# Decoder layer: squared-score causal attention, context mixing, quantised convolutional feed-forward

A Trainium2 kernel in raw Bass, and a series of changes to it. Each change is traced through the code, then its result is given.

Each batch goes through a first norm, query, key and value products, squared causal attention over 16 heads in four groups of five score pieces, a context mixing stage, and a feed-forward part with quantised weights, a three-tap convolution and SiLU. In `iteration(b, ahead, behind)` the attention of batch b runs beside the preparation of batch b + 1 and the feed-forward part of batch b - 1. SP issues the DMAs, PE fills the PSUM tensors `M` and `FB`, ScalarE and VectorE empty them, and GpSimd does the masks, the powers and some elementwise work. Buffers such as `hs`, `cv`, `gl` and `A` have two halves that are used in turn. The engines are ordered against each other by counting semaphores: `wait(eng, named, b, n)` asks for the semaphore's per-batch total times b, plus n.

## The inputs

The reference program's inputs, by name, type and shape:

~~~text
x: float32 [8, 512, 256]
ctx_1024: float32 [8, 512, 256]
L0_attn_Wq: float32 [256, 256]
L0_attn_Wk: float32 [256, 256]
L0_attn_Wv: float32 [256, 256]
L0_attn_Wo: float32 [256, 256]
L0_ffn_w1: float32 [1024, 256]
L0_ffn_conv_w: float32 [1024, 1, 3]
L0_ffn_conv_b: float32 [1024]
L0_ffn_w2: float32 [256, 1024]
~~~

## The kernel

This version passes the check below.

~~~python
import concourse.bass as bass
from concourse import mybir
from contextlib import ExitStack
def decoder_layer(nc, x, ctx_rows, ctx_cols, w_qk, w_v, w_o, w_up, conv_w, conv_b, w_down, out):
    fp32 = mybir.dt.float32
    bf16 = mybir.dt.bfloat16
    ALU = mybir.AluOpType
    ACT = mybir.ActivationFunctionType
    AX = mybir.AxisListType
    B, L, D = x.shape
    F = w_up.shape[1]
    P = 128
    T = L // P
    KD = D // P
    NF = F // P
    HEADS, HD = 16, 16
    GROUP = 4
    GROUPS = HEADS // GROUP
    HALF = HEADS // 2
    BANK = 512
    QSCALE = float(HD) ** -0.5
    LN_EPS = 1e-5
    DEN_EPS = 1e-5
    CLIP = 1e-5
    MAGIC = 12582912.0
    PIECES = GROUP + 1
    NP = GROUPS * PIECES
    TILE_AT = [0, 640, None, 512]
    TILE2_AT = GROUP * 1024
    Q_PART = [0, 0, 1, 1, 0, 2, 1, 2]
    K_PART = [0, 1, 0, 1, 2, 0, 2, 1]
    NG = len(Q_PART)
    with ExitStack() as stack:
        def sb(name, shape, dt=fp32):
            return stack.enter_context(nc.sbuf_tensor(name, shape, dt))
        def sem(name):
            return stack.enter_context(nc.semaphore(name))
        ident = sb("ident", [P, P])
        identb = sb("identb", [P, P], bf16)
        ones = sb("ones", [P, P])
        neg_half = sb("neg_half", [P, T])
        wqk = sb("wqk", [P, KD, 2 * D])
        wv = sb("wv", [P, KD, D])
        wo = sb("wo", [P, KD, D])
        w_up_q = sb("w_up_q", [P, KD, F], bf16)
        w_dn_q = sb("w_dn_q", [P, NF, D], bf16)
        cw = sb("cw", [P, NF, 3])
        cb = sb("cb", [P, NF])
        wsum = sb("wsum", [P, 2])
        wmean = sb("wmean", [P, 2])
        wscale = sb("wscale", [P, 2])
        x_in = sb("x_in", [P, T, D])
        tok = sb("tok", [P, T, D])
        norm1T = sb("norm1T", [P, KD, L])
        parts = [sb(f"part_{n}", [P, 4, L], bf16) for n in ("high", "mid", "low")]
        rest = sb("rest", [P, 2, L])
        Qs = sb("Qs", [P, HALF, 2, L], bf16)
        Ks = sb("Ks", [P, HALF, 2, L], bf16)
        V1 = sb("V1", [P, T, HEADS, 32])
        st1, mv1, ve1, rs1 = sb("st1", [P, T, 6]), sb("mv1", [P, T, 2]), sb("ve1", [P, T]), sb("rs1", [P, T])
        x_res = sb("x_res", [P, T, D])
        A = sb("A", [P, 2, GROUP * 1280])
        oT = sb("oT", [P, GROUPS, L])
        gT = oT
        den = sb("den", [P, T, HEADS])
        rden = sb("rden", [P, T, HEADS])
        rowT = sb("rowT", [P, KD, L])
        x1 = sb("x1", [P, T, D])
        x2 = sb("x2", [P, T, D])
        ctxT = sb("ctxT", [P, KD, L])
        ctxR = sb("ctxR", [P, T, D])
        gl = sb("gl", [P, 2, L])
        st2, mv2, ve2, rs2 = sb("st2", [P, T, 6]), sb("mv2", [P, T, 2]), sb("ve2", [P, T]), sb("rs2", [P, T])
        xn3 = sb("xn3", [P, T, D])
        xq = sb("xq", [P, T, D], bf16)
        xqT = sb("xqT", [P, KD, L], bf16)
        sB = sb("sB", [P, L])
        hs = sb("hs", [P, 2, L + 2])
        cv = sb("cv", [P, 2, L])
        act_out = sb("act_out", [P, NF, L])
        w_raw = act_out[:, :, :].rearrange("p f t -> p (f t)")
        am = sb("am", [P, L])
        s2B = sB
        hq = sb("hq", [P, NF, L], bf16)
        st3, mv3, ve3, rs3 = sb("st3", [P, T, 6]), sb("mv3", [P, T, 2]), sb("ve3", [P, T]), sb("rs3", [P, T])
        mx3, sc3, sdq = sb("mx3", [P, T]), sb("sc3", [P, T]), sb("sdq", [P, T])
        mx4, sc4, sdq4 = sb("mx4", [P, T]), sb("sc4", [P, T]), sb("sdq4", [P, T])
        M = stack.enter_context(nc.psum_tensor("M", [P, 6, BANK], fp32))
        FB = stack.enter_context(nc.psum_tensor("FB", [P, 2, BANK], fp32))
        per = {}
        def psem(name, n):
            s = sem(name)
            per[name] = n
            return name, s
        w_qkv_loaded = sem("w_qkv_loaded")
        w_rest_loaded = sem("w_rest_loaded")
        waited = sem("waited")
        raw_loaded = sem("raw_loaded")
        consts_ready = sem("consts_ready")
        setup_dve = sem("setup_dve")
        wsum_ready = sem("wsum_ready")
        wtotal_ready = sem("wtotal_ready")
        weights_quantised = sem("weights_quantised")
        x_in_loaded = psem("x_in_loaded", 16)
        var1_ready = psem("var1_ready", 1)
        rstd1_ready = psem("rstd1_ready", 1)
        xn1_ready = psem("xn1_ready", 1)
        xn1T_in_psum = psem("xn1T_in_psum", KD)
        xn1T_ready = psem("xn1T_ready", KD)
        qk_in_psum = psem("qk_in_psum", 4)
        high_ready = psem("high_ready", 4)
        rest_ready = psem("rest_ready", 4)
        mid_ready = psem("mid_ready", 2)
        low_ready = psem("low_ready", 2)
        spread = psem("spread", 2 * NG * 16)
        v_in_psum = psem("v_in_psum", 2)
        v_ready = psem("v_ready", 2)
        pre_chain = psem("pre_chain", 2)
        x_res_ready = psem("x_res_ready", 16)
        ctx_loaded = psem("ctx_loaded", 32)
        scores_ready = psem("scores_ready", NP)
        squared = psem("squared", NP)
        masked = psem("masked", 3 * GROUPS)
        values_summed = psem("values_summed", GROUPS)
        oT_ready = psem("oT_ready", GROUPS)
        o_in_psum = psem("o_in_psum", T)
        o_normed = psem("o_normed", 1)
        onT_in_psum = psem("onT_in_psum", KD)
        onT_ready = psem("onT_ready", KD)
        wo_in_psum = psem("wo_in_psum", 2)
        x1_ready = psem("x1_ready", 2)
        var2_ready = psem("var2_ready", 1)
        rstd2_ready = psem("rstd2_ready", 1)
        xn2_ready = psem("xn2_ready", 1)
        xn2T_in_psum = psem("xn2T_in_psum", KD)
        xn2T_ready = psem("xn2T_ready", KD)
        h1_in_psum = psem("h1_in_psum", T)
        gelu_ready = psem("gelu_ready", T)
        gated = psem("gated", T)
        mix_in_psum = psem("mix_in_psum", 2)
        x2_ready = psem("x2_ready", 2)
        main_chain = psem("main_chain", 4)
        var3_ready = psem("var3_ready", 1)
        rstd3_ready = psem("rstd3_ready", 1)
        xq_ready = psem("xq_ready", 1)
        xqT_in_psum = psem("xqT_in_psum", 1)
        xqT_ready = psem("xqT_ready", 1)
        s_in_psum = psem("s_in_psum", 1)
        sB_ready = psem("sB_ready", 1)
        up_in_psum = psem("up_in_psum", NF)
        hs_ready = psem("hs_ready", NF)
        centre_ready = psem("centre_ready", NF)
        conv_ready = psem("conv_ready", NF)
        silu_ready = psem("silu_ready", NF)
        am_ready = psem("am_ready", 1)
        amT_in_psum = psem("amT_in_psum", 1)
        s2_ready = psem("s2_ready", 1)
        s2_in_psum = psem("s2_in_psum", 1)
        s2B_ready = psem("s2B_ready", 1)
        scaled = psem("scaled", NF)
        hq_ready = psem("hq_ready", NF // 2)
        down_in_psum = psem("down_in_psum", 2)
        out_ready = psem("out_ready", 1)
        rows_free = psem("rows_free", 16)
        ffn_chain = psem("ffn_chain", 10 + NF)
        hidden_chain = psem("hidden_chain", 5)
        def wait(eng, named, b, n):
            value = per[named[0]] * b + n
            if isinstance(value, int) and value <= 0:
                return
            eng.wait_ge(named[1], value)
        def settle(eng):
            eng.sem_inc(waited, 1)
        class Chain:
            def __init__(self, eng, named, b):
                self.eng, self.named, self.b, self.n = eng, named, b, 0
            def link(self, ins):
                self.n += 1
                ins.then_inc(self.named[1], 1)
                wait(self.eng, self.named, self.b, self.n)
            def end(self):
                assert self.n == per[self.named[0]], (self.named[0], self.n)
        def rows(dram, b):
            return dram[bass.ds(b, 1), :, :].rearrange("o (t p) d -> p (o t) d", p=P)
        block = stack.enter_context(nc.Block())
        @block.sync
        def _(sp):
            def load_x(b):
                wait(sp, xn1_ready, b, 0)
                settle(sp)
                wait(sp, x_res_ready, b, 0)
                settle(sp)
                sp.dma_start(x_in[:, :, :], rows(x, b)).then_inc(x_in_loaded[1], 16)
            def copy_x(b):
                wait(sp, x_in_loaded, b, 16)
                wait(sp, x1_ready, b, 0)
                sp.dma_start(x_res[:, :, :], x_in[:, :, :]).then_inc(x_res_ready[1], 16)
            def load_ctx(b):
                wait(sp, mix_in_psum, b, 0)
                settle(sp)
                sp.dma_start(ctxT[:, :, :], ctx_cols[bass.ds(b, 1), :, :].rearrange(
                    "o (k p) t -> p (o k) t", p=P)).then_inc(ctx_loaded[1], 16)
                sp.dma_start(ctxR[:, :, :], rows(ctx_rows, b)).then_inc(ctx_loaded[1], 16)
            def spread_side(b, side):
                dst, which = ((Qs, Q_PART), (Ks, K_PART))[side]
                wait(sp, scores_ready, b, 0)
                settle(sp)
                for part, ready, n in ((0, high_ready, 2), (1, mid_ready, 1), (2, low_ready, 1)):
                    wait(sp, ready, b, n * (side + 1))
                    for g in range(NG):
                        if which[g] == part:
                            sp.dma_start(dst[16 * g:16 * g + 16, :, :, :].rearrange("d h m t -> d (h m t)"),
                                         parts[part][:, 2 * side:2 * side + 2, :].rearrange("p m t -> p (m t)")
                                         ).then_inc(spread[1], 16)
            def store(b):
                wait(sp, out_ready, b, 1)
                settle(sp)
                sp.dma_start(rows(out, b), xn3[:, :, :]).then_inc(rows_free[1], 16)
            def iteration(b, ahead, behind):
                if ahead:
                    load_x(b + 1)
                load_ctx(b)
                if ahead:
                    spread_side(b + 1, 0)
                    copy_x(b + 1)
                    spread_side(b + 1, 1)
                if behind:
                    store(b - 1)
            sp.sem_inc(rows_free[1], 16)
            load_x(0)
            sp.dma_start(wqk[:, :, :], w_qk.rearrange("(k p) n -> p k n", p=P)).then_inc(w_qkv_loaded, 16)
            sp.dma_start(wv[:, :, :], w_v.rearrange("(k p) n -> p k n", p=P)).then_inc(w_qkv_loaded, 16)
            copy_x(0)
            spread_side(0, 0)
            sp.dma_start(wo[:, :, :], w_o.rearrange("(k p) n -> p k n", p=P)).then_inc(w_rest_loaded, 16)
            spread_side(0, 1)
            sp.dma_start(cw[:, :, :], conv_w).then_inc(w_rest_loaded, 16)
            sp.dma_start(cb[:, :], conv_b).then_inc(w_rest_loaded, 16)
            sp.dma_start(w_raw[:, 0:KD * F].rearrange("p (k n) -> p k n", k=KD),
                         w_up.rearrange("(k p) n -> p k n", p=P)).then_inc(raw_loaded, 16)
            sp.dma_start(w_raw[:, KD * F:2 * KD * F].rearrange("p (f n) -> p f n", f=NF),
                         w_down.rearrange("(f p) n -> p f n", p=P)).then_inc(raw_loaded, 16)
            iteration(0, True, False)
            with sp.Fori(1, B - 1) as b:
                iteration(b, True, True)
            iteration(B - 1, False, True)
            store(B - 1)
            sp.wait_ge(rows_free[1], 16 * B + 16)
        @block.gpsimd
        def _(pool):
            def rstd(b, var_ready, ve, rs, ready):
                wait(pool, var_ready, b, 1)
                pool.tensor_tensor(rs[:, :], ve[:, :], neg_half[:, :], ALU.pow).then_inc(ready[1], 1)
            def mask(b, g):
                a = A[:, g % 2, :]
                wait(pool, squared, b, PIECES * g + GROUP)
                settle(pool)
                first = a[:, 0:TILE2_AT].rearrange("p (h n) -> p h n", h=GROUP)[:, :, 0:P]
                pool.affine_select(out=first, in_=first, compare_op=ALU.is_ge, fill=0.0, base=0,
                                   pattern=[[0, GROUP], [1, P]], channel_multiplier=-1).then_inc(masked[1], 1)
                pair = a[:, 0:TILE2_AT].rearrange("p (h n) -> p h n", h=GROUP)[:, :, TILE_AT[3]:TILE_AT[3] + 2 * P]\
                    .rearrange("p h (j c) -> p h j c", j=2)
                pool.affine_select(out=pair, in_=pair, compare_op=ALU.is_ge, fill=0.0, base=0,
                                   pattern=[[0, GROUP], [0, 2], [1, P]], channel_multiplier=-1).then_inc(masked[1], 1)
                wait(pool, squared, b, PIECES * g + PIECES)
                settle(pool)
                second = a[:, TILE2_AT:TILE2_AT + 1024].rearrange("p (h n) -> p h n", h=GROUP)[:, :, 0:P]
                pool.affine_select(out=second, in_=second, compare_op=ALU.is_ge, fill=0.0, base=0,
                                   pattern=[[0, GROUP], [1, P]], channel_multiplier=-1).then_inc(masked[1], 1)
            def low_part(b, side):
                wait(pool, rest_ready, b, 2 * side + 2)
                wait(pool, mid_ready, b, side + 1)
                pool.tensor_tensor(parts[2][:, 2 * side:2 * side + 2, :], rest[:, :, :],
                                   parts[1][:, 2 * side:2 * side + 2, :], ALU.subtract).then_inc(low_ready[1], 1)
            def scale_hidden(b, f0, f1):
                wait(pool, s2B_ready, b, 1)
                for f in range(f0, f1):
                    pool.tensor_tensor(act_out[:, f, :], act_out[:, f, :], s2B[:, :], ALU.mult)\
                        .then_inc(scaled[1], 1)
            def iteration(b, ahead, behind):
                if behind:
                    rstd(b - 1, var3_ready, ve3, rs3, rstd3_ready)
                if ahead:
                    rstd(b + 1, var1_ready, ve1, rs1, rstd1_ready)
                for g in range(GROUPS):
                    mask(b, g)
                if ahead:
                    low_part(b + 1, 0)
                rstd(b, var2_ready, ve2, rs2, rstd2_ready)
                if ahead:
                    low_part(b + 1, 1)
                if behind:
                    scale_hidden(b - 1, 0, NF)
            pool.memset(ident[:, :], 0.0).then_inc(consts_ready, 1)
            pool.memset(ones[:, :], 1.0).then_inc(consts_ready, 1)
            pool.memset(neg_half[:, :], -0.5).then_inc(consts_ready, 1)
            pool.wait_ge(consts_ready, 3)
            pool.affine_select(out=ident[:, :], in_=ident[:, :], compare_op=ALU.not_equal, fill=1.0,
                               base=0, pattern=[[-1, P]], channel_multiplier=1).then_inc(consts_ready, 1)
            pool.memset(V1[:, :, :, HD:32], 0.0).then_inc(consts_ready, 1)
            pool.wait_ge(consts_ready, 5)
            pool.memset(V1[:, :, :, HD:HD + 1], 1.0).then_inc(consts_ready, 1)
            pool.memset(hs[:, :, 0:1], 0.0).then_inc(consts_ready, 1)
            pool.memset(hs[:, :, L + 1:L + 2], 0.0).then_inc(consts_ready, 1)
            rstd(0, var1_ready, ve1, rs1, rstd1_ready)
            low_part(0, 0)
            low_part(0, 1)
            iteration(0, True, False)
            with pool.Fori(1, B - 1) as b:
                iteration(b, True, True)
            iteration(B - 1, False, True)
            rstd(B - 1, var3_ready, ve3, rs3, rstd3_ready)
            scale_hidden(B - 1, 0, NF)
        @block.scalar
        def _(act):
            def copy_out(dst, src, ready):
                act.activation(dst, src, ACT.Copy).then_inc(ready[1], 1)
            def xn1T_copy(b):
                for k in range(KD):
                    wait(act, xn1T_in_psum, b, k + 1)
                    copy_out(norm1T[:, k, :], M[:, 4 + k, :], xn1T_ready)
            def high_part(b, m):
                wait(act, qk_in_psum, b, m + 1)
                if m % 2 == 0:
                    wait(act, spread, b, 0)
                copy_out(parts[0][:, m, :], M[:, 4 + m % 2, :], high_ready)
            def v_copy(b):
                for j in range(2):
                    wait(act, v_in_psum, b, j + 1)
                    copy_out(V1[:, 2 * j:2 * j + 2, :, 0:HD],
                             M[:, j, :].rearrange("p (t h d) -> p t h d", t=2, h=HEADS), v_ready)
            def square(b, g, n):
                p = PIECES * g + n
                wait(act, scores_ready, b, p + 1)
                if n == 0:
                    wait(act, values_summed, b, g - 1)
                act.activation(A[:, g % 2, n * 1024:(n + 1) * 1024],
                               M[:, 2 * (p % 2):2 * (p % 2) + 2, :].rearrange("p a n -> p (a n)"),
                               ACT.Square, scale=QSCALE).then_inc(squared[1], 1)
            def oT_copy(b, g):
                wait(act, values_summed, b, g + 1)
                if g == 0:
                    wait(act, mix_in_psum, b, 0)
                copy_out(oT[:, g, :], M[:, 4 + g % 2, :], oT_ready)
            def rowT_copy(b, in_psum, bank, ready):
                for k in range(KD):
                    wait(act, in_psum, b, k + 1)
                    copy_out(rowT[:, k, :], M[:, bank + k, :], ready)
            def gelu(b):
                for f in range(T):
                    wait(act, h1_in_psum, b, f + 1)
                    wait(act, gated, b, f - 1)
                    act.activation(gl[:, f % 2, :], M[:, (0, 1, 4, 5)[f], :], ACT.Gelu).then_inc(gelu_ready[1], 1)
            def xqT_copy(b):
                wait(act, xqT_in_psum, b, 1)
                copy_out(xqT[:, :, :].rearrange("p k t -> p (k t)"), FB[:, 0, :].bitcast(bf16), xqT_ready)
                wait(act, s_in_psum, b, 1)
                copy_out(sB[:, :], FB[:, 1, :], sB_ready)
            def centre_tap(b, f):
                wait(act, hs_ready, b, f + 1)
                if f >= 2:
                    wait(act, silu_ready, b, f - 1)
                act.activation(cv[:, f % 2, :], hs[:, f % 2, 1:L + 1], ACT.Identity,
                               scale=cw[:, f, 1:2], bias=cb[:, f:f + 1]).then_inc(centre_ready[1], 1)
            def silu(b, f):
                wait(act, conv_ready, b, f + 1)
                act.activation(act_out[:, f, :], cv[:, f % 2, :], ACT.Silu).then_inc(silu_ready[1], 1)
            def s2B_copy(b):
                wait(act, s2_in_psum, b, 1)
                copy_out(s2B[:, :], FB[:, 1, :], s2B_ready)
            def squares(b, g, n0=0, n1=PIECES):
                for n in range(n0, n1):
                    square(b, g, n)
            def attention(b, behind):
                squares(b, 0)
                squares(b, 1)
                if behind:
                    xqT_copy(b - 1)
                squares(b, 2, 0, 1)
                if behind:
                    centre_tap(b - 1, 0)
                squares(b, 2, 1, 2)
                if behind:
                    centre_tap(b - 1, 1)
                    silu(b - 1, 0)
                squares(b, 2, 2, 4)
                oT_copy(b, 0)
                squares(b, 2, 4)
                if behind:
                    centre_tap(b - 1, 2)
                    silu(b - 1, 1)
                squares(b, 3, 0, 1)
                if behind:
                    centre_tap(b - 1, 3)
                    silu(b - 1, 2)
                squares(b, 3, 1, 2)
                if behind:
                    centre_tap(b - 1, 4)
                    silu(b - 1, 3)
                squares(b, 3, 2, 3)
                oT_copy(b, 1)
                squares(b, 3, 3)
                if behind:
                    centre_tap(b - 1, 5)
                    silu(b - 1, 4)
                oT_copy(b, 2)
                if behind:
                    centre_tap(b - 1, 6)
                    silu(b - 1, 5)
                oT_copy(b, 3)
                if behind:
                    centre_tap(b - 1, 7)
                    silu(b - 1, 6)
                    silu(b - 1, 7)
            def iteration(b, ahead, behind):
                attention(b, behind)
                if ahead:
                    xn1T_copy(b + 1)
                    high_part(b + 1, 0)
                    high_part(b + 1, 1)
                rowT_copy(b, onT_in_psum, 0, onT_ready)
                if behind:
                    s2B_copy(b - 1)
                if ahead:
                    high_part(b + 1, 2)
                    high_part(b + 1, 3)
                    v_copy(b + 1)
                rowT_copy(b, xn2T_in_psum, 2, xn2T_ready)
                gelu(b)
            xn1T_copy(0)
            for m in range(4):
                high_part(0, m)
            v_copy(0)
            iteration(0, True, False)
            with act.Fori(1, B - 1) as b:
                iteration(b, True, True)
            iteration(B - 1, False, True)
            xqT_copy(B - 1)
            for f in range(NF):
                centre_tap(B - 1, f)
                if f >= 1:
                    silu(B - 1, f - 1)
            silu(B - 1, NF - 1)
            s2B_copy(B - 1)
        @block.vector
        def _(dve):
            def norm_stats(chain, src, st, mv, ve, var_ready):
                for t in range(T):
                    ins = dve.bn_stats(st[:, t, :], src[:, t, :])
                chain.link(ins)
                settle(dve)
                for t in range(T):
                    ins = dve.bn_aggr(mv[:, t, :], st[:, t, :])
                chain.link(ins)
                dve.tensor_scalar(ve[:, :], mv[:, :, 1], LN_EPS, None, ALU.add).then_inc(var_ready[1], 1)
            def norm_apply(dst, src, mv, rs):
                for t in range(T):
                    ins = dve.tensor_scalar(dst[:, t, :], src[:, t, :], mv[:, t, 0:1], rs[:, t:t + 1],
                                            ALU.subtract, ALU.mult)
                return ins
            def pre_stats(b):
                wait(dve, x_in_loaded, b, 16)
                chain = Chain(dve, pre_chain, b)
                norm_stats(chain, x_in, st1, mv1, ve1, var1_ready)
                chain.end()
            def pre_norm(b):
                wait(dve, rstd1_ready, b, 1)
                wait(dve, xn2T_in_psum, b, -KD)
                norm_apply(tok, x_in, mv1, rs1).then_inc(xn1_ready[1], 1)
            def split(b, side):
                for j in range(2):
                    m = 2 * side + j
                    wait(dve, high_ready, b, m + 1)
                    wait(dve, low_ready, b, side)
                    dve.tensor_tensor(rest[:, j, :], M[:, 4 + j, :], parts[0][:, m, :], ALU.subtract)\
                        .then_inc(rest_ready[1], 1)
                wait(dve, rest_ready, b, 2 * side + 2)
                dve.tensor_copy(parts[1][:, 2 * side:2 * side + 2, :], rest[:, :, :]).then_inc(mid_ready[1], 1)
            def normalise(b, chain, ahead):
                wait(dve, o_in_psum, b, T)
                z = M[:, 0:T, :].rearrange("p t (h n) -> p t h n", n=32)[:, :, :, HD]
                chain.link(dve.tensor_scalar(den[:, :, :], z, DEN_EPS, None, ALU.add))
                chain.link(dve.reciprocal(rden[:, :, :], den[:, :, :]))
                if ahead:
                    wait(dve, xn1T_in_psum, b + 1, KD)
                for t in range(T):
                    ins = dve.tensor_tensor(
                        tok[:, t, :].rearrange("p (h d) -> p h d", h=HEADS),
                        M[:, t, :].rearrange("p (h n) -> p h n", n=32)[:, :, 0:HD],
                        rden[:, t, :].unsqueeze(2).to_broadcast([P, HEADS, HD]), ALU.mult)
                ins.then_inc(o_normed[1], 1)
            def add_attention(b):
                wait(dve, x_res_ready, b, 16)
                for j in range(2):
                    wait(dve, wo_in_psum, b, j + 1)
                    dve.tensor_tensor(x1[:, 2 * j:2 * j + 2, :].rearrange("p t d -> p (t d)"), M[:, 2 + j, :],
                                      x_res[:, 2 * j:2 * j + 2, :].rearrange("p t d -> p (t d)"), ALU.add)\
                        .then_inc(x1_ready[1], 1)
            def norm2(b, chain):
                wait(dve, x1_ready, b, 2)
                norm_stats(chain, x1, st2, mv2, ve2, var2_ready)
                wait(dve, rstd2_ready, b, 1)
                wait(dve, onT_in_psum, b, KD)
                norm_apply(tok, x1, mv2, rs2).then_inc(xn2_ready[1], 1)
            def gate(b):
                for f in range(T):
                    wait(dve, gelu_ready, b, f + 1)
                    dve.tensor_tensor(gT[:, f, :], M[:, (0, 1, 4, 5)[f], :], gl[:, f % 2, :], ALU.mult)\
                        .then_inc(gated[1], 1)
            def add_mix(b):
                wait(dve, out_ready, b, 0)
                for j in range(2):
                    wait(dve, mix_in_psum, b, j + 1)
                    dve.tensor_tensor(x2[:, 2 * j:2 * j + 2, :].rearrange("p t d -> p (t d)"), M[:, 2 + j, :],
                                      x1[:, 2 * j:2 * j + 2, :].rearrange("p t d -> p (t d)"), ALU.add)\
                        .then_inc(x2_ready[1], 1)
            def ffn_stats(b, chain):
                wait(dve, x2_ready, b, 2)
                norm_stats(chain, x2, st3, mv3, ve3, var3_ready)
            def scales(chain, mx, sc, sd, w):
                chain.link(dve.tensor_scalar(mx[:, :], mx[:, :], CLIP, None, ALU.max))
                chain.link(dve.reciprocal(sc[:, :], mx[:, :]))
                chain.link(dve.tensor_scalar(sc[:, :], sc[:, :], 127.0, None, ALU.mult))
                chain.link(dve.reciprocal(sd[:, :], sc[:, :]))
                return dve.tensor_scalar(sd[:, :], sd[:, :], wmean[:, w:w + 1], None, ALU.mult)
            def quantise(b, chain):
                wait(dve, rstd3_ready, b, 1)
                wait(dve, rows_free, b, 16)
                chain.link(norm_apply(xn3, x2, mv3, rs3))
                chain.link(dve.tensor_reduce(mx3[:, :], xn3[:, :, :], AX.X, ALU.max, apply_absolute_value=True))
                chain.link(scales(chain, mx3, sc3, sdq, 0))
                for t in range(T):
                    ins = dve.tensor_scalar(xn3[:, t, :], xn3[:, t, :], sc3[:, t:t + 1], MAGIC, ALU.mult, ALU.add)
                chain.link(ins)
                dve.tensor_scalar(xq[:, :, :], xn3[:, :, :], -MAGIC, None, ALU.add).then_inc(xq_ready[1], 1)
            def up_scaled(b, f):
                wait(dve, up_in_psum, b, f + 1)
                if f == 0:
                    wait(dve, sB_ready, b, 1)
                if f >= 2:
                    wait(dve, conv_ready, b, f - 1)
                dve.tensor_tensor(hs[:, f % 2, 1:L + 1], FB[:, f % 2, :], sB[:, :], ALU.mult)\
                    .then_inc(hs_ready[1], 1)
            def side_taps(b, f, chain):
                wait(dve, centre_ready, b, f + 1)
                chain.link(dve.scalar_tensor_tensor(out=cv[:, f % 2, :], in0=hs[:, f % 2, 0:L], scalar=cw[:, f, 0:1],
                                                    in1=cv[:, f % 2, :], op0=ALU.mult, op1=ALU.add))
                dve.scalar_tensor_tensor(out=cv[:, f % 2, :], in0=hs[:, f % 2, 2:L + 2], scalar=cw[:, f, 2:3],
                                         in1=cv[:, f % 2, :], op0=ALU.mult, op1=ALU.add)\
                    .then_inc(conv_ready[1], 1)
            def ffn_conv(b, chain):
                for f in range(NF):
                    up_scaled(b, f)
                    if f >= 1:
                        side_taps(b, f - 1, chain)
                side_taps(b, NF - 1, chain)
            def hidden_max(b):
                wait(dve, silu_ready, b, NF)
                dve.tensor_reduce(am[:, :], act_out[:, :, :].rearrange("p f t -> p t f"), AX.X, ALU.max,
                                  apply_absolute_value=True).then_inc(am_ready[1], 1)
            def hidden_scales(b):
                wait(dve, amT_in_psum, b, 1)
                chain = Chain(dve, hidden_chain, b)
                chain.link(dve.tensor_reduce(mx4[:, :], FB[:, 0, :].rearrange("p (t n) -> p t n", t=T), AX.X, ALU.max))
                scales(chain, mx4, sc4, sdq4, 1).then_inc(s2_ready[1], 1)
                chain.end()
            def hidden_round(b):
                for j in range(NF // 2):
                    wait(dve, scaled, b, 2 * j + 2)
                    dve.tensor_scalar(hq[:, 2 * j:2 * j + 2, :], act_out[:, 2 * j:2 * j + 2, :], MAGIC, -MAGIC,
                                      ALU.add, ALU.add).then_inc(hq_ready[1], 1)
            def finish(b):
                for t in range(T):
                    if t % 2 == 0:
                        wait(dve, down_in_psum, b, t // 2 + 1)
                    ins = dve.scalar_tensor_tensor(out=xn3[:, t, :], in0=FB[:, t // 2, (t % 2) * D:(t % 2 + 1) * D],
                                                   scalar=sdq4[:, t:t + 1], in1=x2[:, t, :],
                                                   op0=ALU.mult, op1=ALU.add)
                ins.then_inc(out_ready[1], 1)
            def quantise_weights():
                n = [0]
                def link(ins):
                    n[0] += 1
                    ins.then_inc(setup_dve, 1)
                    dve.wait_ge(setup_dve, n[0])
                dve.wait_ge(raw_loaded, 32)
                dve.tensor_reduce(wsum[:, 0:1], w_raw[:, 0:KD * F], AX.X, ALU.add, apply_absolute_value=True)
                dve.tensor_reduce(wsum[:, 1:2], w_raw[:, KD * F:2 * KD * F], AX.X, ALU.add,
                                  apply_absolute_value=True).then_inc(wsum_ready, 1)
                dve.wait_ge(wtotal_ready, 1)
                link(dve.tensor_scalar(wmean[:, :], FB[:, 0, 0:2], 1.0 / (D * F), CLIP, ALU.mult, ALU.max))
                link(dve.reciprocal(wscale[:, :], wmean[:, :]))
                for w, q in enumerate((w_up_q[:, :, :].rearrange("p k n -> p (k n)"),
                                       w_dn_q[:, :, :].rearrange("p f n -> p (f n)"))):
                    raw = w_raw[:, w * KD * F:(w + 1) * KD * F]
                    link(dve.tensor_scalar(raw, raw, wscale[:, w:w + 1], MAGIC, ALU.mult, ALU.add))
                    link(dve.tensor_scalar(raw, raw, -MAGIC, 1.0, ALU.add, ALU.min))
                    dve.tensor_scalar(q, raw, -1.0, None, ALU.max).then_inc(weights_quantised, 1)
            def iteration(b, ahead, behind):
                main = Chain(dve, main_chain, b)
                if behind:
                    ffn = Chain(dve, ffn_chain, b - 1)
                    ffn_stats(b - 1, ffn)
                if ahead:
                    pre_stats(b + 1)
                if behind:
                    quantise(b - 1, ffn)
                if ahead:
                    pre_norm(b + 1)
                if behind:
                    ffn_conv(b - 1, ffn)
                    ffn.end()
                    hidden_max(b - 1)
                elif ahead:
                    quantise_weights()
                normalise(b, main, ahead)
                if ahead:
                    split(b + 1, 0)
                if behind:
                    hidden_scales(b - 1)
                add_attention(b)
                norm2(b, main)
                main.end()
                if ahead:
                    split(b + 1, 1)
                gate(b)
                if behind:
                    hidden_round(b - 1)
                    finish(b - 1)
                add_mix(b)
            dve.wait_ge(consts_ready, 8)
            dve.tensor_copy(identb[:, :], ident[:, :]).then_inc(consts_ready, 1)
            pre_stats(0)
            pre_norm(0)
            split(0, 0)
            split(0, 1)
            dve.wait_ge(w_rest_loaded, 16 * 3)
            iteration(0, True, False)
            with dve.Fori(1, B - 1) as b:
                iteration(b, True, True)
            iteration(B - 1, False, True)
            last = B - 1
            ffn = Chain(dve, ffn_chain, last)
            ffn_stats(last, ffn)
            quantise(last, ffn)
            ffn_conv(last, ffn)
            ffn.end()
            hidden_max(last)
            hidden_scales(last)
            hidden_round(last)
            finish(last)
        @block.tensor
        def _(pe):
            def transpose_rows(src, bank, in_psum):
                for k in range(KD):
                    for t in range(T):
                        ins = pe.transpose(M[:, bank + k, t * P:(t + 1) * P], src[:, t, k * P:(k + 1) * P], ident[:, :])
                    ins.then_inc(in_psum[1], 1)
            def product(dst, pairs):
                for n, (lhsT, rhs) in enumerate(pairs):
                    ins = pe.matmul(dst, lhsT, rhs, start=(n == 0), stop=(n == len(pairs) - 1))
                return ins
            def xn1T(b):
                wait(pe, xn1_ready, b, 1)
                wait(pe, oT_ready, b, 0)
                transpose_rows(tok, 4, xn1T_in_psum)
            def qk(b, m):
                wait(pe, xn1T_ready, b, KD)
                wait(pe, rest_ready, b, m - 1)
                product(M[:, 4 + m % 2, :], [(wqk[:, k, m * P:(m + 1) * P], norm1T[:, k, :]) for k in range(KD)])\
                    .then_inc(qk_in_psum[1], 1)
            def v(b):
                wait(pe, onT_ready, b, 0)
                for j in range(2):
                    for t in (2 * j, 2 * j + 1):
                        ins = product(M[:, j, (t % 2) * D:(t % 2 + 1) * D],
                                      [(norm1T[:, k, t * P:(t + 1) * P], wv[:, k, :]) for k in range(KD)])
                    ins.then_inc(v_in_psum[1], 1)
            def scores(b, g):
                for n in range(PIECES):
                    p = PIECES * g + n
                    if p == 0:
                        wait(pe, spread, b, per["spread"])
                        wait(pe, v_ready, b, 2)
                        wait(pe, gated, b, 0)
                    elif p == 1:
                        wait(pe, x2_ready, b, 0)
                    else:
                        wait(pe, squared, b, p - 1)
                    lo = 2 * (p % 2)
                    if n < GROUP:
                        h = GROUP * g + n
                        q, k = Qs[:, h % HALF, h // HALF, :], Ks[:, h % HALF, h // HALF, :]
                        for j in (0, 1, 3):
                            at = TILE_AT[j]
                            ins = pe.matmul(M[:, lo + at // BANK, at % BANK:at % BANK + L - j * P],
                                            k[:, j * P:(j + 1) * P], q[:, j * P:L], start=True, stop=True)
                    else:
                        for a in range(GROUP):
                            h = GROUP * g + a
                            q, k = Qs[:, h % HALF, h // HALF, :], Ks[:, h % HALF, h // HALF, :]
                            at = a * 256
                            ins = pe.matmul(M[:, lo + at // BANK, at % BANK:at % BANK + 256],
                                            k[:, 2 * P:3 * P], q[:, 2 * P:L], start=True, stop=True)
                    ins.then_inc(scores_ready[1], 1)
            def values(b, g):
                wait(pe, masked, b, 3 * g + 3)
                if g < 2:
                    wait(pe, gated, b, 0)
                    wait(pe, rest_ready, b, 4)
                    wait(pe, v_ready, b, 2)
                else:
                    wait(pe, oT_ready, b, g - 1)
                for j in range(T):
                    for a in range(GROUP):
                        at = a * 1024 + TILE_AT[j] if j != 2 else TILE2_AT + a * 256
                        ins = pe.matmul(M[32 * a:32 * a + 32, 4 + g % 2, j * P:L], V1[:, j, GROUP * g + a, :],
                                        A[:, g % 2, at:at + L - j * P], start=(j == 0), stop=(j == T - 1))
                ins.then_inc(values_summed[1], 1)
            def o_rows(b):
                wait(pe, squared, b, NP)
                wait(pe, oT_ready, b, GROUPS)
                for t in range(T):
                    for g in range(GROUPS):
                        ins = pe.transpose(M[:, t, g * P:(g + 1) * P], oT[:, g, t * P:(t + 1) * P], ident[:, :])
                    ins.then_inc(o_in_psum[1], 1)
            def onT(b):
                wait(pe, o_normed, b, 1)
                transpose_rows(tok, 0, onT_in_psum)
            def token_product(bank, lhs, rhs, n, in_psum):
                for j in range(2):
                    for t in (2 * j, 2 * j + 1):
                        ins = product(M[:, bank + j, (t % 2) * D:(t % 2 + 1) * D],
                                      [(lhs[:, k, t * P:(t + 1) * P], rhs[:, k, :]) for k in range(n)])
                    ins.then_inc(in_psum[1], 1)
            def wo_product(b):
                wait(pe, onT_ready, b, KD)
                token_product(2, rowT, wo, KD, wo_in_psum)
            def xn2T(b):
                wait(pe, xn2_ready, b, 1)
                transpose_rows(tok, 2, xn2T_in_psum)
            def context_up(b, ahead):
                wait(pe, ctx_loaded, b, 32)
                wait(pe, xn2T_ready, b, KD)
                for f, bank in enumerate((0, 1, 4, 5)):
                    if f == 0 and ahead:
                        wait(pe, v_ready, b + 1, 2)
                    if f == 2 and ahead:
                        wait(pe, rest_ready, b + 1, 4)
                    product(M[:, bank, :], [(ctxT[:, k, f * P:(f + 1) * P], rowT[:, k, :]) for k in range(KD)])\
                        .then_inc(h1_in_psum[1], 1)
            def context_down(b):
                wait(pe, gated, b, T)
                token_product(2, gT, ctxR, T, mix_in_psum)
            def xqT_and_scales(b):
                wait(pe, xq_ready, b, 1)
                xqT_ps = FB[:, 0, :].bitcast(bf16)
                for k in range(KD):
                    for t in range(T):
                        ins = pe.transpose(xqT_ps[:, k * L + t * P:k * L + (t + 1) * P],
                                           xq[:, t, k * P:(k + 1) * P], identb[:, :])
                ins.then_inc(xqT_in_psum[1], 1)
                spread_scales(sdq).then_inc(s_in_psum[1], 1)
            def spread_scales(s):
                for t in range(T):
                    ins = pe.transpose(FB[:, 1, t * P:(t + 1) * P], s[:, t:t + 1].to_broadcast([P, P]), ident[:, :])
                return ins
            def ffn_up(b, f):
                if f == 0:
                    wait(pe, xqT_ready, b, 1)
                if f == 1:
                    wait(pe, sB_ready, b, 1)
                if f >= 2:
                    wait(pe, hs_ready, b, f - 1)
                product(FB[:, f % 2, :], [(w_up_q[:, k, f * P:(f + 1) * P], xqT[:, k, :]) for k in range(KD)])\
                    .then_inc(up_in_psum[1], 1)
            def hidden_max_rows(b):
                wait(pe, am_ready, b, 1)
                wait(pe, hs_ready, b, NF)
                for t in range(T):
                    ins = pe.transpose(FB[:, 0, t * P:(t + 1) * P], am[:, t * P:(t + 1) * P], ident[:, :])
                ins.then_inc(amT_in_psum[1], 1)
            def hidden_scales(b):
                wait(pe, s2_ready, b, 1)
                spread_scales(sc4).then_inc(s2_in_psum[1], 1)
            def ffn_down(b):
                wait(pe, s2B_ready, b, 1)
                wait(pe, hq_ready, b, NF // 2)
                for j in range(2):
                    for t in (2 * j, 2 * j + 1):
                        ins = product(FB[:, j, (t % 2) * D:(t % 2 + 1) * D],
                                      [(hq[:, f, t * P:(t + 1) * P], w_dn_q[:, f, :]) for f in range(NF)])
                    ins.then_inc(down_in_psum[1], 1)
            def weights_total():
                pe.wait_ge(wsum_ready, 1)
                pe.matmul(FB[:, 0, 0:2], ones[:, :], wsum[:, :], start=True, stop=True).then_inc(wtotal_ready, 1)
            def attention(b, behind):
                ups = iter(range(NF if behind else 0))
                def up(n):
                    for _ in range(n):
                        f = next(ups, None)
                        if f is not None:
                            ffn_up(b - 1, f)
                scores(b, 0)
                scores(b, 1)
                if behind:
                    xqT_and_scales(b - 1)
                values(b, 0)
                up(2)
                scores(b, 2)
                up(1)
                values(b, 1)
                up(2)
                scores(b, 3)
                up(1)
                values(b, 2)
                up(1)
                values(b, 3)
                up(1)
                if not behind:
                    weights_total()
            def iteration(b, ahead, behind):
                attention(b, behind)
                o_rows(b)
                if ahead:
                    xn1T(b + 1)
                    qk(b + 1, 0)
                    qk(b + 1, 1)
                onT(b)
                wo_product(b)
                if behind:
                    hidden_max_rows(b - 1)
                if ahead:
                    qk(b + 1, 2)
                    qk(b + 1, 3)
                if behind:
                    hidden_scales(b - 1)
                if ahead:
                    v(b + 1)
                xn2T(b)
                context_up(b, ahead)
                if behind:
                    ffn_down(b - 1)
                context_down(b)
            pe.wait_ge(consts_ready, 9)
            pe.wait_ge(w_qkv_loaded, 16 * 2)
            xn1T(0)
            for m in range(4):
                qk(0, m)
            v(0)
            pe.wait_ge(w_rest_loaded, 16 * 3)
            iteration(0, True, False)
            pe.wait_ge(weights_quantised, 2)
            with pe.Fori(1, B - 1) as b:
                iteration(b, True, True)
            iteration(B - 1, False, True)
            xqT_and_scales(B - 1)
            for f in range(NF):
                ffn_up(B - 1, f)
            hidden_max_rows(B - 1)
            hidden_scales(B - 1)
            ffn_down(B - 1)
def kernel(**inputs):
    import numpy as np
    import concourse.bacc as bacc
    from concourse.bass_utils import run_bass_kernel_spmd
    a = {n: np.asarray(v) for n, v in inputs.items()}
    D = a["x"].shape[2]
    H = 16
    P = 128
    def dims_outside_heads(w):
        return w.reshape(D, 2, H // 2, D // H).transpose(0, 1, 3, 2).reshape(D, D)
    conv_w = a["L0_ffn_conv_w"]
    arrays = {
        "x": a["x"],
        "ctx_rows": a["ctx_1024"],
        "ctx_cols": a["ctx_1024"].transpose(0, 2, 1),
        "w_qk": np.concatenate([dims_outside_heads(a["L0_attn_Wq"]), dims_outside_heads(a["L0_attn_Wk"])], axis=1),
        "w_v": a["L0_attn_Wv"],
        "w_o": a["L0_attn_Wo"],
        "w_up": a["L0_ffn_w1"].T,
        "conv_w": conv_w.reshape(-1, P, 3).transpose(1, 0, 2),
        "conv_b": a["L0_ffn_conv_b"].reshape(-1, P).T,
        "w_down": a["L0_ffn_w2"].T,
    }
    arrays = {n: np.ascontiguousarray(v) for n, v in arrays.items()}
    nc = bacc.Bacc("TRN2", target_bir_lowering=False, num_devices=1)
    args = [nc.dram_tensor(n, v.shape, mybir.dt.from_np(v.dtype), kind="ExternalInput").ap()
            for n, v in arrays.items()]
    out = nc.dram_tensor("out", a["x"].shape, mybir.dt.from_np(a["x"].dtype), kind="ExternalOutput").ap()
    decoder_layer(nc, *args, out)
    return run_bass_kernel_spmd(nc, [arrays], core_ids=[0]).results[0]["out"]
~~~

## The check

Each version is built for the chip and then run in the instruction-level simulator with its race detector on. The run must end, and the outputs must be finite and agree with the reference within bounds. A version can fail by a data race (a PSUM bank conflict among them), a semaphore race, a deadlock, NaN or inf, wrong values, a read of memory that it has not written, or a refusal by the build. The simulator fills memory that was never written with NaN and refuses most reads of bytes that still belong to an earlier tile.

## Change 1, to the kernel above

~~~diff
--- before.py
+++ after.py
@@ -161,7 +161,7 @@
         hq_ready = psem("hq_ready", NF // 2)
         down_in_psum = psem("down_in_psum", 2)
         out_ready = psem("out_ready", 1)
-        rows_free = psem("rows_free", 16)
+        out_stored = psem("out_stored", 16)
         ffn_chain = psem("ffn_chain", 10 + NF)
         hidden_chain = psem("hidden_chain", 5)
         def wait(eng, named, b, n):
@@ -187,7 +187,6 @@
         def _(sp):
             def load_x(b):
                 wait(sp, xn1_ready, b, 0)
-                settle(sp)
                 wait(sp, x_res_ready, b, 0)
                 settle(sp)
                 sp.dma_start(x_in[:, :, :], rows(x, b)).then_inc(x_in_loaded[1], 16)
@@ -215,7 +214,7 @@
             def store(b):
                 wait(sp, out_ready, b, 1)
                 settle(sp)
-                sp.dma_start(rows(out, b), xn3[:, :, :]).then_inc(rows_free[1], 16)
+                sp.dma_start(rows(out, b), xn3[:, :, :]).then_inc(out_stored[1], 16)
             def iteration(b, ahead, behind):
                 if ahead:
                     load_x(b + 1)
@@ -226,7 +225,6 @@
                     spread_side(b + 1, 1)
                 if behind:
                     store(b - 1)
-            sp.sem_inc(rows_free[1], 16)
             load_x(0)
             sp.dma_start(wqk[:, :, :], w_qk.rearrange("(k p) n -> p k n", p=P)).then_inc(w_qkv_loaded, 16)
             sp.dma_start(wv[:, :, :], w_v.rearrange("(k p) n -> p k n", p=P)).then_inc(w_qkv_loaded, 16)
@@ -245,7 +243,7 @@
                 iteration(b, True, True)
             iteration(B - 1, False, True)
             store(B - 1)
-            sp.wait_ge(rows_free[1], 16 * B + 16)
+            sp.wait_ge(out_stored[1], 16 * B)
         @block.gpsimd
         def _(pool):
             def rstd(b, var_ready, ve, rs, ready):
@@ -358,8 +356,6 @@
                 copy_out(sB[:, :], FB[:, 1, :], sB_ready)
             def centre_tap(b, f):
                 wait(act, hs_ready, b, f + 1)
-                if f >= 2:
-                    wait(act, silu_ready, b, f - 1)
                 act.activation(cv[:, f % 2, :], hs[:, f % 2, 1:L + 1], ACT.Identity,
                                scale=cw[:, f, 1:2], bias=cb[:, f:f + 1]).then_inc(centre_ready[1], 1)
             def silu(b, f):
@@ -508,7 +504,6 @@
                     dve.tensor_tensor(gT[:, f, :], M[:, (0, 1, 4, 5)[f], :], gl[:, f % 2, :], ALU.mult)\
                         .then_inc(gated[1], 1)
             def add_mix(b):
-                wait(dve, out_ready, b, 0)
                 for j in range(2):
                     wait(dve, mix_in_psum, b, j + 1)
                     dve.tensor_tensor(x2[:, 2 * j:2 * j + 2, :].rearrange("p t d -> p (t d)"), M[:, 2 + j, :],
@@ -525,7 +520,7 @@
                 return dve.tensor_scalar(sd[:, :], sd[:, :], wmean[:, w:w + 1], None, ALU.mult)
             def quantise(b, chain):
                 wait(dve, rstd3_ready, b, 1)
-                wait(dve, rows_free, b, 16)
+                wait(dve, out_stored, b, 0)
                 chain.link(norm_apply(xn3, x2, mv3, rs3))
                 chain.link(dve.tensor_reduce(mx3[:, :], xn3[:, :, :], AX.X, ALU.max, apply_absolute_value=True))
                 chain.link(scales(chain, mx3, sc3, sdq, 0))
@@ -538,7 +533,7 @@
                 if f == 0:
                     wait(dve, sB_ready, b, 1)
                 if f >= 2:
-                    wait(dve, conv_ready, b, f - 1)
+                    wait(dve, centre_ready, b, f - 1)
                 dve.tensor_tensor(hs[:, f % 2, 1:L + 1], FB[:, f % 2, :], sB[:, :], ALU.mult)\
                     .then_inc(hs_ready[1], 1)
             def side_taps(b, f, chain):
@@ -754,6 +749,7 @@
                 token_product(2, gT, ctxR, T, mix_in_psum)
             def xqT_and_scales(b):
                 wait(pe, xq_ready, b, 1)
+                wait(pe, out_ready, b, 0)
                 xqT_ps = FB[:, 0, :].bitcast(bf16)
                 for k in range(KD):
                     for t in range(T):
~~~

The change replaces `rows_free` with `out_stored`, drops its initial increment, removes waits in `centre_tap` and `add_mix` and a settle in `load_x`, retargets `up_scaled`'s wait to `centre_ready`, and adds one in `xqT_and_scales`. Two things are to be checked: whether halves of `hs` and `cv` are overwritten only after `side_taps` and `silu` read them, and whether `add_mix` overwrites `x2` only after `finish` reads it.

`ffn_conv` puts `up_scaled` of f = 3 directly behind `side_taps` of f = 1 on VectorE. The second `scalar_tensor_tensor` there reads `hs[:, f % 2, 2:L + 2]`, half 1, and raises only `conv_ready`; `up_scaled` then writes half 1. Its line `wait(dve, centre_ready, b, f - 1)` asks for two centre taps, and `side_taps` of f = 1 had itself waited for two. Its `up_in_psum` count of 4 comes from `ffn_up` 3, behind group 2's scores, which waited for thirteen squares; the thirteenth stands behind `silu` 0 on ACT and in front of `silu` 1. At f = 2 that path covers half 0. At f = 3 the write has no completion of the half 1 read in front of it. `centre_tap` 3 likewise lacks `silu` 1's completion on `cv`, but needs this write's `hs_ready`, so it comes later.

`finish(b - 1)` reads `x2` in four instructions and raises `out_ready`. `add_mix(b)` waits only for `mix_in_psum`, which reaches back through `ffn_down` to `hidden_round`. This further fault stands after `ffn_conv` in the iteration, so the `hs` write races first.

Verdict: it fails with a data race.

Result: the version failed with a data race.

~~~text
RaceCondition: Single-core race (core 0)
WRITE(hs) without proper synchronization with prior op READ(hs) which is DVE instruction #120, but this WRITE is only synchronized with DVE instructions through #119.
Prior Instruction I-1178 : DVE TensorScalarPtr wait:S[ffn_chain]>=R[DVE_tmp_1175] out=[dt.float32@cv_set+512:[[1024, 128], [1, 512]]] in=[dt.float32@hs_set+516:[[1028, 128], [1, 512]], dt.float32@cw_set+5:[[24, 128], [1, 1]], dt.float32@cv_set+512:[[1024, 128], [1, 512]]] op0=AluOpType.mult reverse0=False op1=AluOpType.add reverse1=False apply_transpose=False is_tensor_scalar_addr=False is_scalar_tensor_tensor=True is_tensor_tensor_scan=False negate_second_output=False  update:S[conv_ready]++1
[cut]
~~~

## Change 2, to the kernel above

~~~diff
--- before.py
+++ after.py
@@ -161,7 +161,7 @@
         hq_ready = psem("hq_ready", NF // 2)
         down_in_psum = psem("down_in_psum", 2)
         out_ready = psem("out_ready", 1)
-        rows_free = psem("rows_free", 16)
+        out_stored = psem("out_stored", 16)
         ffn_chain = psem("ffn_chain", 10 + NF)
         hidden_chain = psem("hidden_chain", 5)
         def wait(eng, named, b, n):
@@ -215,7 +215,7 @@
             def store(b):
                 wait(sp, out_ready, b, 1)
                 settle(sp)
-                sp.dma_start(rows(out, b), xn3[:, :, :]).then_inc(rows_free[1], 16)
+                sp.dma_start(rows(out, b), xn3[:, :, :]).then_inc(out_stored[1], 16)
             def iteration(b, ahead, behind):
                 if ahead:
                     load_x(b + 1)
@@ -226,7 +226,6 @@
                     spread_side(b + 1, 1)
                 if behind:
                     store(b - 1)
-            sp.sem_inc(rows_free[1], 16)
             load_x(0)
             sp.dma_start(wqk[:, :, :], w_qk.rearrange("(k p) n -> p k n", p=P)).then_inc(w_qkv_loaded, 16)
             sp.dma_start(wv[:, :, :], w_v.rearrange("(k p) n -> p k n", p=P)).then_inc(w_qkv_loaded, 16)
@@ -245,7 +244,7 @@
                 iteration(b, True, True)
             iteration(B - 1, False, True)
             store(B - 1)
-            sp.wait_ge(rows_free[1], 16 * B + 16)
+            sp.wait_ge(out_stored[1], 16 * B)
         @block.gpsimd
         def _(pool):
             def rstd(b, var_ready, ve, rs, ready):
@@ -508,7 +507,6 @@
                     dve.tensor_tensor(gT[:, f, :], M[:, (0, 1, 4, 5)[f], :], gl[:, f % 2, :], ALU.mult)\
                         .then_inc(gated[1], 1)
             def add_mix(b):
-                wait(dve, out_ready, b, 0)
                 for j in range(2):
                     wait(dve, mix_in_psum, b, j + 1)
                     dve.tensor_tensor(x2[:, 2 * j:2 * j + 2, :].rearrange("p t d -> p (t d)"), M[:, 2 + j, :],
@@ -525,7 +523,7 @@
                 return dve.tensor_scalar(sd[:, :], sd[:, :], wmean[:, w:w + 1], None, ALU.mult)
             def quantise(b, chain):
                 wait(dve, rstd3_ready, b, 1)
-                wait(dve, rows_free, b, 16)
+                wait(dve, out_stored, b, 0)
                 chain.link(norm_apply(xn3, x2, mv3, rs3))
                 chain.link(dve.tensor_reduce(mx3[:, :], xn3[:, :, :], AX.X, ALU.max, apply_absolute_value=True))
                 chain.link(scales(chain, mx3, sc3, sdq, 0))
@@ -538,7 +536,7 @@
                 if f == 0:
                     wait(dve, sB_ready, b, 1)
                 if f >= 2:
-                    wait(dve, conv_ready, b, f - 1)
+                    wait(dve, centre_ready, b, f - 1)
                 dve.tensor_tensor(hs[:, f % 2, 1:L + 1], FB[:, f % 2, :], sB[:, :], ALU.mult)\
                     .then_inc(hs_ready[1], 1)
             def side_taps(b, f, chain):
@@ -754,6 +752,7 @@
                 token_product(2, gT, ctxR, T, mix_in_psum)
             def xqT_and_scales(b):
                 wait(pe, xq_ready, b, 1)
+                wait(pe, out_ready, b, 0)
                 xqT_ps = FB[:, 0, :].bitcast(bf16)
                 for k in range(KD):
                     for t in range(T):
~~~

The change replaces `rows_free` with `out_stored`, which starts at zero, drops `add_mix`'s wait on `out_ready`, makes `up_scaled` wait on `centre_ready`, and adds an `out_ready` wait to `xqT_and_scales`. Two things are to be checked: whether `up_scaled` overwrites a half of `hs` only after `side_taps` has read it, and whether `add_mix` overwrites `x2` only after `finish` has read it.

`hs` has two halves, so f = 1 and f = 3 share half 1. `side_taps` of f = 1 first waits for `centre_ready` 2, links its first instruction to `ffn_chain`, and then issues a second that reads `hs[:, f % 2, 2:L + 2]` and raises `conv_ready`. The next VectorE operation is `up_scaled` of f = 3, whose `wait(dve, centre_ready, b, f - 1)` asks for 2, a count already reached before that read began. `up_in_psum` 4 reaches, through PE and `squared` 13, only to `silu` 0, which follows `side_taps` of f = 0.

Queue order gives the start, not the completion: the Trainium skill, "VectorE: DVE Perf Modes", calls the DRAIN between operations no data-visibility fence. The write of half 1 therefore stands unordered against the read in front of it.

`add_mix(b)` has a second fault. `finish(b - 1)` reads `x2` immediately in front of it and raises `out_ready`, while `mix_in_psum` follows `ffn_down(b - 1)`, which needed `hidden_round` but not `finish(b - 1)`. Within one iteration `ffn_conv` runs before `add_mix`, so `hs` is met first.

Verdict: it fails with a data race.

Result: the version failed with a data race.

~~~text
RaceCondition: Single-core race (core 0)
WRITE(hs) without proper synchronization with prior op READ(hs) which is DVE instruction #120, but this WRITE is only synchronized with DVE instructions through #119.
Prior Instruction I-1199 : DVE TensorScalarPtr wait:S[ffn_chain]>=R[DVE_tmp_1196] out=[dt.float32@cv_set+512:[[1024, 128], [1, 512]]] in=[dt.float32@hs_set+516:[[1028, 128], [1, 512]], dt.float32@cw_set+5:[[24, 128], [1, 1]], dt.float32@cv_set+512:[[1024, 128], [1, 512]]] op0=AluOpType.mult reverse0=False op1=AluOpType.add reverse1=False apply_transpose=False is_tensor_scalar_addr=False is_scalar_tensor_tensor=True is_tensor_tensor_scan=False negate_second_output=False  update:S[conv_ready]++1
[cut]
~~~

## Change 3, to the kernel above

~~~diff
--- before.py
+++ after.py
@@ -161,7 +161,7 @@
         hq_ready = psem("hq_ready", NF // 2)
         down_in_psum = psem("down_in_psum", 2)
         out_ready = psem("out_ready", 1)
-        rows_free = psem("rows_free", 16)
+        out_stored = psem("out_stored", 16)
         ffn_chain = psem("ffn_chain", 10 + NF)
         hidden_chain = psem("hidden_chain", 5)
         def wait(eng, named, b, n):
@@ -215,7 +215,7 @@
             def store(b):
                 wait(sp, out_ready, b, 1)
                 settle(sp)
-                sp.dma_start(rows(out, b), xn3[:, :, :]).then_inc(rows_free[1], 16)
+                sp.dma_start(rows(out, b), xn3[:, :, :]).then_inc(out_stored[1], 16)
             def iteration(b, ahead, behind):
                 if ahead:
                     load_x(b + 1)
@@ -226,7 +226,6 @@
                     spread_side(b + 1, 1)
                 if behind:
                     store(b - 1)
-            sp.sem_inc(rows_free[1], 16)
             load_x(0)
             sp.dma_start(wqk[:, :, :], w_qk.rearrange("(k p) n -> p k n", p=P)).then_inc(w_qkv_loaded, 16)
             sp.dma_start(wv[:, :, :], w_v.rearrange("(k p) n -> p k n", p=P)).then_inc(w_qkv_loaded, 16)
@@ -245,7 +244,7 @@
                 iteration(b, True, True)
             iteration(B - 1, False, True)
             store(B - 1)
-            sp.wait_ge(rows_free[1], 16 * B + 16)
+            sp.wait_ge(out_stored[1], 16 * B)
         @block.gpsimd
         def _(pool):
             def rstd(b, var_ready, ve, rs, ready):
@@ -358,8 +357,6 @@
                 copy_out(sB[:, :], FB[:, 1, :], sB_ready)
             def centre_tap(b, f):
                 wait(act, hs_ready, b, f + 1)
-                if f >= 2:
-                    wait(act, silu_ready, b, f - 1)
                 act.activation(cv[:, f % 2, :], hs[:, f % 2, 1:L + 1], ACT.Identity,
                                scale=cw[:, f, 1:2], bias=cb[:, f:f + 1]).then_inc(centre_ready[1], 1)
             def silu(b, f):
@@ -525,7 +522,7 @@
                 return dve.tensor_scalar(sd[:, :], sd[:, :], wmean[:, w:w + 1], None, ALU.mult)
             def quantise(b, chain):
                 wait(dve, rstd3_ready, b, 1)
-                wait(dve, rows_free, b, 16)
+                wait(dve, out_stored, b, 0)
                 chain.link(norm_apply(xn3, x2, mv3, rs3))
                 chain.link(dve.tensor_reduce(mx3[:, :], xn3[:, :, :], AX.X, ALU.max, apply_absolute_value=True))
                 chain.link(scales(chain, mx3, sc3, sdq, 0))
@@ -754,6 +751,7 @@
                 token_product(2, gT, ctxR, T, mix_in_psum)
             def xqT_and_scales(b):
                 wait(pe, xq_ready, b, 1)
+                wait(pe, out_ready, b, 0)
                 xqT_ps = FB[:, 0, :].bitcast(bf16)
                 for k in range(KD):
                     for t in range(T):
~~~

The change replaces `rows_free` with `out_stored`, which starts at zero, drops `centre_tap`'s wait on `silu_ready`, and adds an `out_ready` wait to `xqT_and_scales`. Two things are to be checked: whether `centre_tap` overwrites a half of `cv` only after `silu` has read it, and whether `quantise` overwrites `xn3` only after the previous batch's `store` has read it.

`cv` has two halves, so `centre_tap` 3 writes the half that `silu` 1 reads. ACT's order in `attention` is square 13, `oT_copy(b, 0)`, square 14, `centre_tap` 2, `silu` 1, square 15, `centre_tap` 3, counting squares from 0. The tap's one wait is `wait(act, hs_ready, b, f + 1)`, four rows. The fourth comes from `up_scaled` 3, which waits for `conv_ready` 2, the same count that lets `silu` 1 begin. Square 15 waited for `scores_ready` 16, and that scores piece waited for `squared` 14, which ends at square 13.

At f = 2 the scores piece behind square 14 needed thirteen squares, and the thirteenth stands behind `silu` 0 on the strict-FIFO queue. At f = 3 the counts seen stop at square 13, in front of `silu` 1, so none of them shows that `silu` 1 has ended. The write to `cv` races with that read.

`quantise` writes `xn3` after `wait(dve, out_stored, b, 0)`, a count of 16b. Stores of batches 0 to b - 1 add 16 each from zero, so batch b - 1's store has landed. That place holds.

Verdict: it fails with a data race.

Result: the version failed with a data race.

~~~text
RaceCondition: Single-core race (core 0)
WRITE(cv) without proper synchronization with prior op READ(cv) which is Activation instruction #71, but this WRITE is only synchronized with Activation instructions through #67.
Prior Instruction I-630 : ACT Activation wait:S[conv_ready]>=R[Activation_tmp_602] out=[dt.float32@act_out_set+512:[[4096, 128], [1, 512]]] in=[dt.float32@cv_set+512:[[1024, 128], [1, 512]], 0, 1, 0] func=ActivationFunctionType.Silu  update:S[silu_ready]++1
Current Instruction I-641 : ACT Activation wait:S[hs_ready]>=R[Activation_tmp_638] out=[dt.float32@cv_set+512:[[1024, 128], [1, 512]]] in=[dt.float32@hs_set+515:[[1028, 128], [1, 512]], dt.float32@cb_set+3:[[8, 128], [1, 1]], dt.float32@cw_set+10:[[24, 128], [1, 1]], 0] func=ActivationFunctionType.Identity  update:S[centre_ready]++1
~~~

## Change 4, to the kernel above

~~~diff
--- before.py
+++ after.py
@@ -161,7 +161,7 @@
         hq_ready = psem("hq_ready", NF // 2)
         down_in_psum = psem("down_in_psum", 2)
         out_ready = psem("out_ready", 1)
-        rows_free = psem("rows_free", 16)
+        out_stored = psem("out_stored", 16)
         ffn_chain = psem("ffn_chain", 10 + NF)
         hidden_chain = psem("hidden_chain", 5)
         def wait(eng, named, b, n):
@@ -187,7 +187,6 @@
         def _(sp):
             def load_x(b):
                 wait(sp, xn1_ready, b, 0)
-                settle(sp)
                 wait(sp, x_res_ready, b, 0)
                 settle(sp)
                 sp.dma_start(x_in[:, :, :], rows(x, b)).then_inc(x_in_loaded[1], 16)
@@ -215,7 +214,7 @@
             def store(b):
                 wait(sp, out_ready, b, 1)
                 settle(sp)
-                sp.dma_start(rows(out, b), xn3[:, :, :]).then_inc(rows_free[1], 16)
+                sp.dma_start(rows(out, b), xn3[:, :, :]).then_inc(out_stored[1], 16)
             def iteration(b, ahead, behind):
                 if ahead:
                     load_x(b + 1)
@@ -226,7 +225,6 @@
                     spread_side(b + 1, 1)
                 if behind:
                     store(b - 1)
-            sp.sem_inc(rows_free[1], 16)
             load_x(0)
             sp.dma_start(wqk[:, :, :], w_qk.rearrange("(k p) n -> p k n", p=P)).then_inc(w_qkv_loaded, 16)
             sp.dma_start(wv[:, :, :], w_v.rearrange("(k p) n -> p k n", p=P)).then_inc(w_qkv_loaded, 16)
@@ -245,7 +243,7 @@
                 iteration(b, True, True)
             iteration(B - 1, False, True)
             store(B - 1)
-            sp.wait_ge(rows_free[1], 16 * B + 16)
+            sp.wait_ge(out_stored[1], 16 * B)
         @block.gpsimd
         def _(pool):
             def rstd(b, var_ready, ve, rs, ready):
@@ -358,8 +356,6 @@
                 copy_out(sB[:, :], FB[:, 1, :], sB_ready)
             def centre_tap(b, f):
                 wait(act, hs_ready, b, f + 1)
-                if f >= 2:
-                    wait(act, silu_ready, b, f - 1)
                 act.activation(cv[:, f % 2, :], hs[:, f % 2, 1:L + 1], ACT.Identity,
                                scale=cw[:, f, 1:2], bias=cb[:, f:f + 1]).then_inc(centre_ready[1], 1)
             def silu(b, f):
@@ -525,7 +521,7 @@
                 return dve.tensor_scalar(sd[:, :], sd[:, :], wmean[:, w:w + 1], None, ALU.mult)
             def quantise(b, chain):
                 wait(dve, rstd3_ready, b, 1)
-                wait(dve, rows_free, b, 16)
+                wait(dve, out_stored, b, 0)
                 chain.link(norm_apply(xn3, x2, mv3, rs3))
                 chain.link(dve.tensor_reduce(mx3[:, :], xn3[:, :, :], AX.X, ALU.max, apply_absolute_value=True))
                 chain.link(scales(chain, mx3, sc3, sdq, 0))
@@ -754,6 +750,7 @@
                 token_product(2, gT, ctxR, T, mix_in_psum)
             def xqT_and_scales(b):
                 wait(pe, xq_ready, b, 1)
+                wait(pe, out_ready, b, 0)
                 xqT_ps = FB[:, 0, :].bitcast(bf16)
                 for k in range(KD):
                     for t in range(T):
~~~

The change replaces `rows_free` with `out_stored`, which starts at zero, drops the first settle in `load_x` and `centre_tap`'s wait on `silu_ready`, and adds an `out_ready` wait to `xqT_and_scales`. Two things are to be checked: whether `load_x` overwrites `x_in` only after `pre_norm` and `copy_x` have read it, and whether `centre_tap` overwrites a half of `cv` only after `silu` has read it.

`load_x(b)` still has two waits in front of its `dma_start`. `wait(sp, xn1_ready, b, 0)` asks for b, one increment per batch on the last instruction of `pre_norm`; `wait(sp, x_res_ready, b, 0)` asks for 16b, the full 16 of each `copy_x`. The Trainium skill, "DMA: Bandwidth & Descriptors", says that semaphore waits happen on the issuing sequencer before dispatch. The dropped `settle` only raised `waited`, so `x_in` is overwritten after `pre_norm` and `copy_x` of batch b - 1 have read it.

`centre_tap` 3 writes half 1 of `cv`, which `silu` 1 reads. Between them on ACT stands only square 15 of the batch, counted from 0. That square waited for `scores_ready` 16, whose piece on PE waited for `squared` 14, so ACT's evidence about itself ends at square 13; square 14, `centre_tap` 2 and `silu` 1 all come later. The remaining `wait(act, hs_ready, b, f + 1)` leads to `up_scaled` 3, and from there to `conv_ready` 2, which is what `silu` 1 needs to start. `silu_ready` 2 marks the end of that read, and the tap goes ahead without it. The write to `cv` races with the read.

Verdict: it fails with a data race.

Result: the version failed with a data race.

~~~text
RaceCondition: Single-core race (core 0)
WRITE(cv) without proper synchronization with prior op READ(cv) which is Activation instruction #71, but this WRITE is only synchronized with Activation instructions through #67.
Prior Instruction I-627 : ACT Activation wait:S[conv_ready]>=R[Activation_tmp_599] out=[dt.float32@act_out_set+512:[[4096, 128], [1, 512]]] in=[dt.float32@cv_set+512:[[1024, 128], [1, 512]], 0, 1, 0] func=ActivationFunctionType.Silu  update:S[silu_ready]++1
Current Instruction I-638 : ACT Activation wait:S[hs_ready]>=R[Activation_tmp_635] out=[dt.float32@cv_set+512:[[1024, 128], [1, 512]]] in=[dt.float32@hs_set+515:[[1028, 128], [1, 512]], dt.float32@cb_set+3:[[8, 128], [1, 1]], dt.float32@cw_set+10:[[24, 128], [1, 1]], 0] func=ActivationFunctionType.Identity  update:S[centre_ready]++1
~~~

## Change 5, to the kernel above

~~~diff
--- before.py
+++ after.py
@@ -161,7 +161,7 @@
         hq_ready = psem("hq_ready", NF // 2)
         down_in_psum = psem("down_in_psum", 2)
         out_ready = psem("out_ready", 1)
-        rows_free = psem("rows_free", 16)
+        out_stored = psem("out_stored", 16)
         ffn_chain = psem("ffn_chain", 10 + NF)
         hidden_chain = psem("hidden_chain", 5)
         def wait(eng, named, b, n):
@@ -204,7 +204,6 @@
             def spread_side(b, side):
                 dst, which = ((Qs, Q_PART), (Ks, K_PART))[side]
                 wait(sp, scores_ready, b, 0)
-                settle(sp)
                 for part, ready, n in ((0, high_ready, 2), (1, mid_ready, 1), (2, low_ready, 1)):
                     wait(sp, ready, b, n * (side + 1))
                     for g in range(NG):
@@ -215,7 +214,7 @@
             def store(b):
                 wait(sp, out_ready, b, 1)
                 settle(sp)
-                sp.dma_start(rows(out, b), xn3[:, :, :]).then_inc(rows_free[1], 16)
+                sp.dma_start(rows(out, b), xn3[:, :, :]).then_inc(out_stored[1], 16)
             def iteration(b, ahead, behind):
                 if ahead:
                     load_x(b + 1)
@@ -226,7 +225,6 @@
                     spread_side(b + 1, 1)
                 if behind:
                     store(b - 1)
-            sp.sem_inc(rows_free[1], 16)
             load_x(0)
             sp.dma_start(wqk[:, :, :], w_qk.rearrange("(k p) n -> p k n", p=P)).then_inc(w_qkv_loaded, 16)
             sp.dma_start(wv[:, :, :], w_v.rearrange("(k p) n -> p k n", p=P)).then_inc(w_qkv_loaded, 16)
@@ -245,7 +243,7 @@
                 iteration(b, True, True)
             iteration(B - 1, False, True)
             store(B - 1)
-            sp.wait_ge(rows_free[1], 16 * B + 16)
+            sp.wait_ge(out_stored[1], 16 * B)
         @block.gpsimd
         def _(pool):
             def rstd(b, var_ready, ve, rs, ready):
@@ -253,8 +251,8 @@
                 pool.tensor_tensor(rs[:, :], ve[:, :], neg_half[:, :], ALU.pow).then_inc(ready[1], 1)
             def mask(b, g):
                 a = A[:, g % 2, :]
+                settle(pool)
                 wait(pool, squared, b, PIECES * g + GROUP)
-                settle(pool)
                 first = a[:, 0:TILE2_AT].rearrange("p (h n) -> p h n", h=GROUP)[:, :, 0:P]
                 pool.affine_select(out=first, in_=first, compare_op=ALU.is_ge, fill=0.0, base=0,
                                    pattern=[[0, GROUP], [1, P]], channel_multiplier=-1).then_inc(masked[1], 1)
@@ -525,7 +523,7 @@
                 return dve.tensor_scalar(sd[:, :], sd[:, :], wmean[:, w:w + 1], None, ALU.mult)
             def quantise(b, chain):
                 wait(dve, rstd3_ready, b, 1)
-                wait(dve, rows_free, b, 16)
+                wait(dve, out_stored, b, 0)
                 chain.link(norm_apply(xn3, x2, mv3, rs3))
                 chain.link(dve.tensor_reduce(mx3[:, :], xn3[:, :, :], AX.X, ALU.max, apply_absolute_value=True))
                 chain.link(scales(chain, mx3, sc3, sdq, 0))
@@ -754,6 +752,7 @@
                 token_product(2, gT, ctxR, T, mix_in_psum)
             def xqT_and_scales(b):
                 wait(pe, xq_ready, b, 1)
+                wait(pe, out_ready, b, 0)
                 xqT_ps = FB[:, 0, :].bitcast(bf16)
                 for k in range(KD):
                     for t in range(T):
~~~

The change replaces `rows_free` with `out_stored`, which starts at zero, drops the settle in `spread_side`, moves the first settle in `mask` ahead of its wait, and adds an `out_ready` wait to `xqT_and_scales`. Two things are to be checked: whether `mask` touches `A` only after the `squared` count it needs, and whether `spread_side` overwrites `Qs` and `Ks` only after the previous batch's `scores` have read them.

In `mask` the line `wait(pool, squared, b, PIECES * g + GROUP)` now stands directly before the first `affine_select`. `squared` gains 20 per batch, one per square, and group g's four head pieces are squares 5g to 5g + 3. A count of 20b + 5g + 4 therefore means that the columns of `first` and `pair` are written. The piece at `TILE2_AT` keeps its wait for 5g + 5. The moved `settle` raises `waited` and takes nothing from this order, so `A` is touched after its squares.

`spread_side(b, side)` opens with `scores_ready` at 20b: four groups of five pieces for every earlier batch. Matmuls complete in program order, so batch b - 1's reads of `Qs` and `Ks` are over. The `high_ready`, `mid_ready` and `low_ready` waits follow on SP, and each `dma_start` comes behind the `scores_ready` wait and the wait for its own part.

`out_stored` starts at zero, gains 16 per store, and is asked for 16b, the stores of batches 0 to b - 1. `xqT_and_scales(b)` asks for b of `out_ready`; `finish(b - 1)` runs one VectorE iteration before the `quantise(b)` that PE awaits, so this wait is reachable.

Verdict: it passes the check.

Result: the version passed the check.
